# A change to a kernel

A Trainium2 kernel in Tile. Each change is traced through the code before it is run; then its result is given, and at the end why.

## The inputs

From the reference program:

~~~python
kernel_name = 'mk_adj_preln_d2_adj_64_8a1050'
~~~

The reference program's inputs, by name, type and shape:

~~~text
x: float32 [4096, 64]
adj: float32 [4096, 4096]
L0_gnn_weight: float32 [64, 64]
L0_gnn_bias: float32 [64]
L1_gnn_weight: float32 [64, 64]
L1_gnn_bias: float32 [64]
~~~

## The kernel

This version passes the check below. Parts that the changes do not touch are left out, as marked.

~~~python
import math
from contextlib import ExitStack
import numpy as np
import concourse.bass as bass
import concourse.tile as tile
from concourse import mybir
from concourse.masks import make_identity, make_lower_triangular
from concourse._compat import with_exitstack
F32 = mybir.dt.float32
BF16 = mybir.dt.bfloat16
F8 = mybir.dt.float8e4
AF = mybir.ActivationFunctionType
ALU = mybir.AluOpType
AX = mybir.AxisListType
PSUM = bass.MemoryType.PSUM
P = 128
LN_EPS = 1e-5
MIN_NORM = 1e-15
DEG_MIN = 1e-8
MAX_NEIGH = 100.0
CLIP2 = 2.0 * math.atanh(float(np.float32(1.0 - 1e-5)))
HALF_CLIP2 = float(np.float32(CLIP2 / 2.0))
CLIP2 = 2.0 * HALF_CLIP2
U_MIN = 2e-4
U_SLOPE = 2.0 * (2.0 / 3.0 - 8.0 / 15.0 * U_MIN)
Y_MIN = 2.0 ** -24
B_MIN = 1e-7
LN_SHIFT = 34
# ... lines 29 to 36 stand in the diff
    adj: bass.AP,
    w0: bass.AP,
    b0: bass.AP,
    w1: bass.AP,
    b1: bass.AP,
    out: bass.AP,
):
    nc = tc.nc
    N, D = x.shape
    NB = N // P
    SB = 4
    SW = SB * P
    NS = NB // SB
    DA = D + 2
    x_v = x.rearrange("(b p) c -> p b c", p=P)
    out_v = out.rearrange("(b p) c -> p b c", p=P)
    const = ctx.enter_context(tc.tile_pool(name="const", bufs=1))
    maskp = ctx.enter_context(tc.tile_pool(name="mask", bufs=1))
    vp = ctx.enter_context(tc.tile_pool(name="vp", bufs=1, space=bass.MemoryType.DRAM))
    nc.scalar.preload_act_table_set("natural_log_exp_and_others")
    ident = const.tile([P, P], F32, name="ident")
    make_identity(nc, ident)
    ones = const.tile([P, P], F32, name="ones")
    nc.vector.memset(ones, 1.0)
    shp_c = const.tile([P, 1], F32, name="shp_c")
    nc.vector.memset(shp_c, 0.5 * LN_SHIFT * LN2)
    shm_c = const.tile([P, 1], F32, name="shm_c")
    nc.vector.memset(shm_c, -0.5 * LN_SHIFT * LN2)
    low_c = const.tile([P, 1], F32, name="low_c")
    nc.vector.memset(low_c, U_SLOPE * U_MIN)
    one_deg = const.tile([P, D + 3], BF16, name="one_deg")
    nc.vector.memset(one_deg, 0.0)
    nc.vector.memset(one_deg[:, D + 2 : D + 3], 1.0)
    ident_b = const.tile([P, P], BF16, name="ident_b")
    nc.vector.tensor_copy(ident_b, ident)
    w0_sb = const.tile([D, D], F32, name="w0_sb")
    nc.scalar.dma_start(out=w0_sb, in_=w0)
    w1_sb = const.tile([D, D], F32, name="w1_sb")
    nc.scalar.dma_start(out=w1_sb, in_=w1)
    b0_sb = const.tile([P, D], F32, name="b0_sb")
    nc.scalar.dma_start(out=b0_sb, in_=b0.partition_broadcast(P))
    b1_sb = const.tile([P, D], F32, name="b1_sb")
    nc.scalar.dma_start(out=b1_sb, in_=b1.partition_broadcast(P))
    def cols(t, n=D):
        return t.unsqueeze(2).to_broadcast([t.shape[0], t.shape[1], n])
    def layernorm_relu(pool, xin, h, sq):
        mean = pool.tile([P, NB], F32, name="ln_mean")
        ve = pool.tile([P, NB], F32, name="ln_ve")
        r = pool.tile([P, NB], F32, name="ln_r")
        t = pool.tile([P, NB], F32, name="ln_t")
        nc.vector.tensor_reduce(mean, xin, AX.X, ALU.add)
        nc.vector.tensor_scalar(mean, mean, 1.0 / D, None, ALU.mult)
        nc.vector.tensor_tensor(h, xin, cols(mean), ALU.subtract)
        nc.scalar.activation(sq, h, AF.Square)
        nc.vector.tensor_reduce(ve, sq, AX.X, ALU.add)
        nc.vector.tensor_scalar(ve, ve, 1.0 / D, LN_EPS, ALU.mult, ALU.add)
        nc.scalar.activation(r, ve, AF.Ln)
        nc.scalar.activation(r, r, AF.Exp, scale=-0.5)
        nc.vector.tensor_tensor(t, r, r, ALU.mult)
        nc.vector.tensor_tensor(t, t, ve, ALU.mult)
        nc.vector.tensor_scalar(t, t, -0.5, 1.5, ALU.mult, ALU.add)
        nc.vector.tensor_tensor(r, r, t, ALU.mult)
        nc.vector.scalar_tensor_tensor(h, h, 0.0, cols(r), ALU.max, ALU.mult)
    masks = [maskp.tile([P, NB, SW], F8, name=f"mask{s}") for s in range(NS)]
    v_dram = vp.tile([N, D], F32, name="v_dram")
    with ExitStack() as l0:
        keep = l0.enter_context(tc.tile_pool(name="keep", bufs=1))
        hb = keep.tile([P, NB, DA + 1], F32, name="hb")
        lhs = keep.tile([DA, N], F32, name="lhs")
        bv = keep.tile([P, NB], F32, name="bv")
        ab = keep.tile([P, NB], F32, name="ab")
        rb = keep.tile([P, NB], F32, name="rb")
        sg = keep.tile([P, NB], F32, name="sg")
        nsg = keep.tile([P, NB], F32, name="nsg")
        kap = keep.tile([P, NB], F32, name="kap")
        with tc.tile_pool(name="prep", bufs=1) as prep, tc.tile_pool(
            name="prep_ps", bufs=2, space=PSUM
        ) as pps:
            xin = prep.tile([P, NB, D], F32, name="xin")
            nc.sync.dma_start(out=xin, in_=x_v)
            h = prep.tile([P, NB, D], F32, name="h")
            sq = prep.tile([P, NB, D], F32, name="sq")
            x2 = prep.tile([P, NB], F32, name="x2")
            layernorm_relu(prep, xin, h, sq)
            nc.scalar.activation(sq, h, AF.Square)
            nc.vector.tensor_reduce(x2, sq, AX.X, ALU.add)
            nc.vector.tensor_scalar(bv, x2, -1.0, 1.0, ALU.mult, ALU.add)
            nc.vector.tensor_scalar(ab, bv, -1.0, None, ALU.mult)
# ... lines 125 to 135 left out
            for g in range(NS):
                tp = pps.tile([P, SW], F32, name="tp")
# ... lines 138 to 140 left out
        adjp = l0.enter_context(tc.tile_pool(name="adjp", bufs=4))
# ... lines 142 to 145 left out
        fin = l0.enter_context(tc.tile_pool(name="fin", bufs=1))
        ps_u = l0.enter_context(tc.tile_pool(name="ps_u", bufs=2, space=PSUM))
        ps_a = l0.enter_context(tc.tile_pool(name="ps_a", bufs=2, space=PSUM))
        ps_g = l0.enter_context(tc.tile_pool(name="ps_g", bufs=2, space=PSUM))
        ps_m = l0.enter_context(tc.tile_pool(name="ps_m", bufs=2, space=PSUM))
# ... lines 151 to 156 left out
            tp = ps_m.tile([P, SW], F32, name="mi")
# ... lines 158 to 161 left out
            sp = ps_m.tile([P, SW], F32, name="mi")
# ... lines 163 to 174 left out
        def load(s, j):
            a_sb = adjp.tile([P, SB, P], F32, name="a_sb")
            nc.sync.dma_start(
                out=a_sb,
                in_=adj[bass.ts(s, SW), bass.ts(j, P)].rearrange("(b p) f -> p b f", p=P),
            )
            return a_sb
# ... lines 182 to 211 left out
        def transpose(t):
            a_ps = ps_a.tile([P, SW], BF16, name="a_ps")
            upper = t["a"].bitcast(BF16)
            for k in range(SB):
                nc.tensor.transpose(a_ps[:, bass.ts(k, P)], upper[:, k, 1 : 2 * P : 2], ident_b)
            nc.scalar.activation(masks[t["s"]][:, t["j"], :], a_ps, AF.Copy, saturate=False)
# ... lines 218 to 226 left out
            gs = fin.tile([DA + 1, SW], F32, name="gs")
            nc.scalar.copy(gs, gr["g"][0 : DA + 1, :])
            gp = ps_m.tile([P, SW], F32, name="mi")
# ... lines 230 to 234 left out
            kd = fin.tile([P, SB], F32, name="kd")
# ... lines 236 to 256 left out
            tp = ps_m.tile([P, SW], F32, name="mi")
            for k in range(SB):
                nc.tensor.transpose(tp[0:D, bass.ts(k, P)], tmp[:, k, :], ident)
            at = fin.tile([DA + 1, SW], F32, name="gs")
            nc.scalar.copy(at[0:D, :], tp[0:D, :])
            tr = ps_m.tile([P, SW], F32, name="mi")
# ... lines 263 to 277 left out
        tiles = [(s, j) for s in range(NS) for j in range(NB)]
        live = {}
# ... lines 280 to 302 left out
    l1 = ctx.enter_context(tc.tile_pool(name="l1", bufs=1))
    x1 = l1.tile([P, NB, D], F32, name="x1")
    sup = l1.tile([P, NB, 2 * D], BF16, name="sup")
    sup3 = l1.tile([P, NB, D], BF16, name="sup3")
    tri_f = l1.tile([P, P], F32, name="tri_f")
    make_lower_triangular(nc, tri_f, val=1.0, diag=False)
    nc.vector.scalar_tensor_tensor(tri_f, ident, -BIG, tri_f, ALU.mult, ALU.add)
    before = l1.tile([P, P], BF16, name="before")
    nc.vector.tensor_copy(before, tri_f)
    rest = l1.tile([P, P], BF16, name="rest")
    nc.vector.tensor_scalar(rest, tri_f, -1.0, 1.0, ALU.mult, ALU.add)
    w_c = l1.tile([P, 1], F32, name="w_c")
# ... lines 315 to 318 left out
    nc.gpsimd.iota(rows, pattern=[[P, NB]], base=0, channel_multiplier=1)
    with tc.tile_pool(name="mid", bufs=1) as mid, tc.tile_pool(name="mid2", bufs=2) as mid2, tc.tile_pool(
        name="mid_ps", bufs=2, space=PSUM
    ) as mps:
        nc.sync.dma_start(out=x1, in_=x_v)
        h = mid.tile([P, NB, D], F32, name="h1")
        sq = mid.tile([P, NB, D], F32, name="sq1")
        vn = mid.tile([P, NB], F32, name="vn")
        th = mid.tile([P, NB], F32, name="th")
        v_all = mid.tile([P, NB, D], F32, name="v_all")
        for b in range(NB):
            nc.gpsimd.indirect_dma_start(
                out=v_all[:, b, :],
                out_offset=None,
                in_=v_dram,
                in_offset=bass.IndirectOffsetOnAxis(ap=rows[:, b : b + 1], axis=0),
# ... lines 335 to 342 left out
        nc.vector.tensor_tensor(sq, v_all, cols(th), ALU.mult)
        nc.vector.tensor_tensor(x1, x1, sq, ALU.add)
        layernorm_relu(mid, x1, h, sq)
        for g in range(NS):
            bs = bass.ts(g, SB)
            tp = mps.tile([P, SW], F32, name="tp1")
            for k in range(SB):
                nc.tensor.transpose(tp[0:D, bass.ts(k, P)], h[:, g * SB + k, :], ident)
            ht = mid2.tile([D, SW], F32, name="ht")
            nc.scalar.copy(ht, tp[0:D, :])
            sp = mps.tile([P, SB, D], F32, name="sp1")
            for k in range(SB):
                nc.tensor.matmul(
                    sp[:, k, :], lhsT=ht[:, bass.ts(k, P)], rhs=w1_sb, start=True, stop=True
                )
            res = mid2.tile([P, SB, D], F32, name="res")
            nc.vector.tensor_copy(res, sp)
            parts = [sup[:, bs, 0:D], sup[:, bs, D : 2 * D], sup3[:, bs, :]]
            for n, part in enumerate(parts):
                nc.vector.tensor_copy(part, res)
                if n < 2:
                    nc.vector.tensor_tensor(res, res, part, ALU.subtract)
        nc.vector.tensor_tensor(x1, x1, b1_sb.unsqueeze(1).to_broadcast([P, NB, D]), ALU.add)
    wk = ctx.enter_context(tc.tile_pool(name="wk", bufs=8))
    fk = ctx.enter_context(tc.tile_pool(name="fk", bufs=2))
    def write(s, o_ps, pool):
        bs = bass.ts(s, SB)
        ot = fk.tile([P, SW], F32, name="ot")
        nc.scalar.mul(ot, o_ps, 2.0**W_SHIFT)
        rp = pool.tile([P, SW], F32, name=f"t{s % 4}")
        rpv = rp[:, 0 : SB * D].rearrange("p (k c) -> p k c", k=SB)
        for k in range(SB):
            nc.tensor.matmul(
                rpv[:, k, :], lhsT=ot[:, bass.ts(k, P)], rhs=pair, start=True, stop=True
            )
        o_sb = fk.tile([P, SB, D], F32, name="o_sb")
        nc.vector.tensor_tensor(o_sb, rpv, x1[:, bs, :], ALU.add)
        nc.sync.dma_start(out=out_v[:, bs, :], in_=o_sb)
    for half in range(2):
        with tc.tile_pool(name=f"ps_t{half}", bufs=1, space=PSUM) as ps_t, tc.tile_pool(
            name=f"ps_o{half}", bufs=1, space=PSUM
        ) as ps_o:
            groups = range(half * 4, half * 4 + 4)
            t_ps = {s: ps_t.tile([P, SW], F32, name=f"t{s % 4}") for s in groups}
            o_ps = {s: ps_o.tile([P, SW], F32, name=f"o{s % 4}") for s in groups}
            def gather(j, ws):
                for s, w in ws.items():
                    nc.tensor.matmul(
                        o_ps[s], lhsT=sup[:, j, :], rhs=w, start=(j == NB - 1), stop=(j == 0)
                    )
                for s, w in ws.items():
                    nc.tensor.matmul(
                        o_ps[s][0:D, :],
                        lhsT=sup3[:, j, :],
                        rhs=w,
                        start=False,
                        stop=(j == 0),
                        skip_group_check=True,
                    )
            with tc.manual_schedule():
                prev = None
                for j in reversed(range(NB)):
                    for s in groups:
                        nc.tensor.matmul(
                            t_ps[s],
                            lhsT=before,
                            rhs=masks[s][:, j, :],
                            start=(j == NB - 1),
                            stop=True,
                            skip_group_check=True,
                        )
                    if prev is not None:
                        gather(*prev)
                    ws = {}
                    for s in groups:
                        ws[s] = wk.tile([P, SW], BF16, name="w")
                        nc.scalar.activation(ws[s], t_ps[s], AF.Exp, bias=w_c, scale=-LN2)
                    if j:
                        for s in groups:
                            nc.tensor.matmul(
                                t_ps[s],
                                lhsT=rest,
                                rhs=masks[s][:, j, :],
                                start=False,
                                stop=False,
                                skip_group_check=True,
                            )
                    prev = (j, ws)
# ... lines 431 to 436 stand in the diff
    from concourse.bass_utils import run_bass_kernel_spmd as _run
    nc = _bacc.Bacc("TRN2", target_bir_lowering=False, num_devices=1)
    arrays, args = {}, []
    for name in _INS:
        a = np.ascontiguousarray(inputs[name])
        arrays[f"in_{name}"] = a
        args.append(
            nc.dram_tensor(f"in_{name}", a.shape, mybir.dt.from_np(a.dtype), kind="ExternalInput").ap()
        )
    args.append(nc.dram_tensor("out_0", (4096, 64), F32, kind="ExternalOutput").ap())
    with tile.TileContext(nc) as tc:
        kernel_body(tc, *args)
    r = _run(nc, [arrays], core_ids=[0])
    return r.results[0]["out_0"]
~~~

## The check

Each version is built for the chip and then run in the instruction-level simulator with its race detector on. The run must end, and the outputs must be finite and agree with the reference within bounds. A version can fail by a data race, a semaphore race, a deadlock, NaN or inf, wrong values, a read of memory that it has not written, or a refusal by the build. The simulator fills memory that was never written with NaN and refuses most reads of bytes that still belong to an earlier tile. Tile gives a tile its slot at its first write; tiles of one tag take their slots in the order in which the code first writes them, while other ready work may be reordered; a deadlock over slots is found when the kernel is built.

## Change 1, to the kernel above

~~~diff
--- before.py
+++ after.py
@@ -29,8 +29,23 @@
 LN2 = math.log(2.0)
 BIG = 128.0
 W_SHIFT = 26
+I32 = mybir.dt.int32
+F8W = mybir.dt.float8e5
+QB = 8
+GRP = 16
+CAND = 24
+ELL = 8
+EXTRA = 8
+TAILW = CAND - ELL + EXTRA
+SUB = 40
+REST = 64
+TB = 2
+MAXT = 3
+ROW1 = 4096.0
+W8_SHIFT = 15
+MAX_DEG = 30
 @with_exitstack
-def kernel_body(
+def dense_path(
     ctx: ExitStack,
     tc: tile.TileContext,
     x: bass.AP,
@@ -431,6 +446,688 @@
                 gather(*prev)
             for s in groups:
                 write(s, o_ps[s], ps_t)
+@with_exitstack
+def kernel_body(
+    ctx: ExitStack,
+    tc: tile.TileContext,
+    x: bass.AP,
+    adj: bass.AP,
+    w0: bass.AP,
+    b0: bass.AP,
+    w1: bass.AP,
+    b1: bass.AP,
+    out: bass.AP,
+):
+    nc = tc.nc
+    N, D = x.shape
+    NB = N // P
+    NQ = NB // QB
+    QR = QB * P
+    DT = D + 1
+    UC = 512
+    NU = N // UC
+    NG = N // GRP
+    GB = P // GRP
+    NSL = 2 * ELL + MAXT * TB
+    SB = 4
+    SW = SB * P
+    x_v = x.rearrange("(b p) c -> p b c", p=P)
+    out_v = out.rearrange("(b p) c -> p b c", p=P)
+    dram = ctx.enter_context(tc.tile_pool(name="dram", bufs=1, space=bass.MemoryType.DRAM))
+    tab_d = dram.tile([N, DT], F32, name="tab_d")
+    hp_d = dram.tile([N, 3 * DT], BF16, name="hp_d")
+    tl_d = [dram.tile([QB, P, TAILW], F32, name=f"tl_d{q}") for q in range(NQ)]
+    ta_d = [dram.tile([P, SUB], F32, name=f"ta_d{q}") for q in range(NQ)]
+    flag_d = dram.tile([1, 1], I32, name="flag_d")
+    def by_rows(t):
+        return t.rearrange("(b p) c -> p b c", p=P)
+    with ExitStack() as fast:
+        const = fast.enter_context(tc.tile_pool(name="const", bufs=1))
+        maskp = fast.enter_context(tc.tile_pool(name="mask", bufs=1))
+        nc.scalar.preload_act_table_set("natural_log_exp_and_others")
+        ident = const.tile([P, P], F32, name="ident")
+        make_identity(nc, ident)
+        ident_b = const.tile([P, P], BF16, name="ident_b")
+        nc.vector.tensor_copy(ident_b, ident)
+        shp_c = const.tile([P, 1], F32, name="shp_c")
+        nc.vector.memset(shp_c, 0.5 * LN_SHIFT * LN2)
+        shm_c = const.tile([P, 1], F32, name="shm_c")
+        nc.vector.memset(shm_c, -0.5 * LN_SHIFT * LN2)
+        w_c = const.tile([P, 1], F32, name="w_c")
+        nc.vector.memset(w_c, (W8_SHIFT - BIG) * LN2)
+        b0_sb = const.tile([P, D], F32, name="b0_sb")
+        nc.scalar.dma_start(out=b0_sb, in_=b0.partition_broadcast(P))
+        b1_sb = const.tile([P, D], F32, name="b1_sb")
+        nc.scalar.dma_start(out=b1_sb, in_=b1.partition_broadcast(P))
+        w0_sb = const.tile([D, D], F32, name="w0_sb")
+        nc.scalar.dma_start(out=w0_sb, in_=w0)
+        w1_sb = const.tile([D, D], F32, name="w1_sb")
+        nc.scalar.dma_start(out=w1_sb, in_=w1)
+        before = const.tile([P, P], BF16, name="before")
+        rest = const.tile([P, P], BF16, name="rest_b")
+        part_i = const.tile([P, 1], I32, name="part_i")
+        nc.gpsimd.iota(part_i, pattern=[[0, 1]], base=0, channel_multiplier=1)
+        grp_i = const.tile([P, 1], I32, name="grp_i")
+        nc.vector.tensor_scalar(grp_i, part_i, 4, None, ALU.logical_shift_right)
+        grp = const.tile([P, 1], F32, name="grp")
+        nc.vector.tensor_copy(grp, grp_i)
+        col8_i = const.tile([P, GB], I32, name="col8_i")
+        nc.gpsimd.iota(col8_i, pattern=[[1, GB]], base=0, channel_multiplier=0)
+        gm = const.tile([P, GB], F32, name="gm")
+        nc.vector.tensor_scalar(gm, col8_i, grp, None, ALU.is_equal)
+        pw_i = const.tile([P, 1], I32, name="pw_i")
+        nc.vector.tensor_scalar(pw_i, part_i, GRP - 1, None, ALU.bitwise_and)
+        nc.vector.tensor_scalar(pw_i, pw_i, 135, None, ALU.add)
+        nc.vector.tensor_scalar(pw_i, pw_i, 23, None, ALU.logical_shift_left)
+        pk = const.tile([P, GB], BF16, name="pk")
+        nc.vector.tensor_scalar(pk, gm, pw_i.bitcast(F32), None, ALU.mult)
+        gn = const.tile([1, 2 * NG], BF16, name="gn")
+        ones_r = const.tile([1, P], BF16, name="ones_r")
+        nc.vector.memset(ones_r, 1.0)
+        ones_c = const.tile([P, 1], F32, name="ones_c")
+        nc.vector.memset(ones_c, 1.0)
+        row_b = const.tile([P, 1], F32, name="row_b")
+        nc.vector.tensor_copy(row_b, part_i)
+        nc.vector.tensor_scalar(row_b, row_b, ROW1, ROW1 - 1.0, ALU.mult, ALU.add)
+        row128 = const.tile([P, P], F32, name="row128")
+        full = const.tile([P, NQ, 6], F32, name="full")
+        nc.vector.memset(full, 0.0)
+        bv = const.tile([P, NB], F32, name="bv")
+        kap = const.tile([P, NB], F32, name="kap")
+        srb = const.tile([P, NB], F32, name="srb")
+        deg = const.tile([P, NB], F32, name="deg")
+        ell_v = const.tile([P, NB, ELL], F32, name="ell_v")
+        ell_i = const.tile([P, NB, ELL], I32, name="ell_i")
+        tail_i = const.tile([P, NB, TB], I32, name="tail_i")
+        tail_r = const.tile([P, NB, TB], F32, name="tail_r")
+        acc = const.tile([P, NB, D], F32, name="acc")
+        nc.vector.memset(acc, 0.0)
+        def cols(t, n=D):
+            return t.unsqueeze(2).to_broadcast([t.shape[0], t.shape[1], n])
+        def layernorm_relu(pool, xin, h, sq):
+            nb = xin.shape[1]
+            mean = pool.tile([P, nb], F32, name="ln_mean")
+            ve = pool.tile([P, nb], F32, name="ln_ve")
+            r = pool.tile([P, nb], F32, name="ln_r")
+            t = pool.tile([P, nb], F32, name="ln_t")
+            nc.vector.tensor_reduce(mean, xin, AX.X, ALU.add)
+            nc.vector.tensor_scalar(mean, mean, 1.0 / D, None, ALU.mult)
+            nc.vector.tensor_tensor(h, xin, cols(mean), ALU.subtract)
+            nc.scalar.activation(sq, h, AF.Square)
+            nc.vector.tensor_reduce(ve, sq, AX.X, ALU.add)
+            nc.vector.tensor_scalar(ve, ve, 1.0 / D, LN_EPS, ALU.mult, ALU.add)
+            nc.scalar.activation(r, ve, AF.Ln)
+            nc.scalar.activation(r, r, AF.Exp, scale=-0.5)
+            nc.vector.tensor_tensor(t, r, r, ALU.mult)
+            nc.vector.tensor_tensor(t, t, ve, ALU.mult)
+            nc.vector.tensor_scalar(t, t, -0.5, 1.5, ALU.mult, ALU.add)
+            nc.vector.tensor_tensor(r, r, t, ALU.mult)
+            nc.vector.scalar_tensor_tensor(h, h, 0.0, cols(r), ALU.max, ALU.mult)
+        masks = [maskp.tile([P, NB + 1, QR], F8, name=f"mask{q}") for q in range(NQ)]
+        with tc.tile_pool(name="prep", bufs=1) as prep:
+            gn_i = prep.tile([1, 2 * NG], I32, name="gn_i")
+            nc.gpsimd.iota(gn_i, pattern=[[0, 2], [1, NG]], base=0, channel_multiplier=0)
+            nc.vector.tensor_copy(gn, gn_i)
+            row_i = prep.tile([P, P], I32, name="row_i")
+            nc.gpsimd.iota(row_i, pattern=[[1, P]], base=1, channel_multiplier=0)
+            nc.vector.tensor_copy(row128, row_i)
+            tri_f = prep.tile([P, P], F32, name="tri_f")
+            make_lower_triangular(nc, tri_f, val=1.0, diag=False)
+            nc.vector.scalar_tensor_tensor(tri_f, ident, -BIG, tri_f, ALU.mult, ALU.add)
+            nc.vector.tensor_copy(before, tri_f)
+            nc.vector.tensor_scalar(rest, tri_f, -1.0, 1.0, ALU.mult, ALU.add)
+            xin = prep.tile([P, NB, D], F32, name="xin")
+            nc.sync.dma_start(out=xin, in_=x_v)
+            tab = prep.tile([P, NB, DT], F32, name="tab")
+            sq = prep.tile([P, NB, D], F32, name="sq")
+            x2 = prep.tile([P, NB], F32, name="x2")
+            ab = prep.tile([P, NB], F32, name="ab")
+            sg = prep.tile([P, NB], F32, name="sg")
+            h = tab[:, :, 1:DT]
+            layernorm_relu(prep, xin, h, sq)
+            nc.scalar.activation(sq, h, AF.Square)
+            nc.vector.tensor_reduce(x2, sq, AX.X, ALU.add)
+            nc.vector.tensor_scalar(bv, x2, -1.0, 1.0, ALU.mult, ALU.add)
+            nc.vector.tensor_scalar(ab, bv, -1.0, None, ALU.mult)
+            nc.vector.scalar_tensor_tensor(ab, bv, B_MIN, ab, ALU.max, ALU.max)
+            nc.vector.reciprocal(ab, ab)
+            nc.vector.tensor_scalar(kap, bv, MIN_NORM, 0.5, ALU.max, ALU.mult)
+            nc.vector.tensor_tensor(kap, kap, ab, ALU.mult)
+            nc.vector.tensor_scalar(sg, bv, 0.0, 2.0, ALU.is_ge, ALU.mult)
+            nc.vector.scalar_tensor_tensor(srb, sg, -1.0, ab, ALU.add, ALU.mult)
+            nc.vector.tensor_copy(tab[:, :, 0], srb)
+            nc.sync.dma_start(out=by_rows(tab_d), in_=tab)
+            hp = prep.tile([P, NB, 3, DT], BF16, name="hp")
+            for n in range(3):
+                nc.vector.tensor_copy(hp[:, :, n, :], tab)
+                if n < 2:
+                    nc.vector.tensor_tensor(tab, tab, hp[:, :, n, :], ALU.subtract)
+            nc.sync.dma_start(out=by_rows(hp_d), in_=hp.rearrange("p b n c -> p b (n c)"))
+        adjp = fast.enter_context(tc.tile_pool(name="adjp", bufs=4))
+        gp = fast.enter_context(tc.tile_pool(name="gp", bufs=2))
+        blk = fast.enter_context(tc.tile_pool(name="blk", bufs=1))
+        blk2 = fast.enter_context(tc.tile_pool(name="blk2", bufs=2))
+        lst = fast.enter_context(tc.tile_pool(name="lst", bufs=1))
+        mid = fast.enter_context(tc.tile_pool(name="mid", bufs=1))
+        ps_a = fast.enter_context(tc.tile_pool(name="ps_a", bufs=2, space=PSUM))
+        ps_w = fast.enter_context(tc.tile_pool(name="ps_w", bufs=1, space=PSUM))
+        ps_t = fast.enter_context(tc.tile_pool(name="ps_t", bufs=1, space=PSUM))
+        ps_o = fast.enter_context(tc.tile_pool(name="ps_o", bufs=1, space=PSUM))
+        ps_s = fast.enter_context(tc.tile_pool(name="ps_s", bufs=1, space=PSUM))
+        ps_m = fast.enter_context(tc.tile_pool(name="ps_m", bufs=1, space=PSUM))
+        st = {}
+        def load(rb, n):
+            a_ps = ps_a.tile([P, 2, SB, P], BF16, name="a_ps")
+            for m in range(2):
+                a_sb = adjp.tile([P, UC], F32, name="a_sb")
+                c = 2 * n + m
+                nc.sync.dma_start(out=a_sb, in_=adj[bass.ts(rb, P), bass.ts(c, UC)])
+                upper = a_sb.bitcast(BF16)[:, 1 : 2 * UC : 2]
+                for k in range(SB):
+                    nc.tensor.transpose(a_ps[:, m, k, :], upper[:, bass.ts(k, P)], ident_b)
+            q, b = divmod(rb, QB)
+            nc.scalar.activation(
+                masks[q][:, 2 * SB * n : 2 * SB * n + 2 * SB, bass.ts(b, P)],
+                a_ps.rearrange("p m k f -> p (m k) f"),
+                AF.Copy,
+                saturate=False,
+            )
+        def pack(rb, n):
+            q, b = divmod(rb, QB)
+            if n == 0 and rb % 2 == 0:
+                st["words"] = ps_w.tile([P, 2, NG], F32, name="words")
+                nc.tensor.matmul(
+                    st["words"].rearrange("p k g -> p (k g)"), lhsT=ones_r, rhs=gn,
+                    start=True, stop=True,
+                )
+            words = st["words"]
+            for j in range(2 * SB * n, 2 * SB * n + 2 * SB):
+                nc.tensor.matmul(
+                    words[:, rb % 2, bass.ts(j, GB)],
+                    lhsT=masks[q][:, j, bass.ts(b, P)],
+                    rhs=pk,
+                    start=False,
+                    stop=True,
+                    skip_group_check=True,
+                )
+        def fetch_words(rb):
+            st["wsb"] = lst.tile([P, 2, NG], F32, name="wsb")
+            nc.scalar.copy(st["wsb"], st["words"])
+        def search(rb):
+            q, b = divmod(rb, QB)
+            if b == 0:
+                st["cand", q] = lst.tile([P, QB, CAND], F32, name="cand")
+            src = st["wsb"][:, rb % 2, :]
+            for r in range(CAND // 8):
+                top = st["cand", q][:, b, r * 8 : r * 8 + 8]
+                nc.vector.max(out=top, in_=src)
+                if r < CAND // 8 - 1:
+                    nc.vector.match_replace(
+                        out=src, in_to_replace=top, in_values=src, imm_value=0.0
+                    )
+        def ell_lists(rb):
+            q, b = divmod(rb, QB)
+            w = st["cand", q][:, b : b + 2, 0:ELL]
+            r2 = slice(rb, rb + 2)
+            ci = lst.tile([P, 2, ELL], I32, name="ci2")
+            e = lst.tile([P, 2, ELL], I32, name="e2")
+            kk = lst.tile([P, 2, ELL], F32, name="kk2")
+            t = lst.tile([P, 2, ELL], F32, name="t2")
+            nc.vector.tensor_copy(ci, w)
+            nc.vector.tensor_scalar(
+                ci, ci, NG - 1, 4, ALU.bitwise_and, ALU.logical_shift_left
+            )
+            nc.vector.tensor_scalar(e, w.bitcast(I32), 23, None, ALU.logical_shift_right)
+            nc.vector.tensor_scalar(kk, e, -134.0, None, ALU.add)
+            nc.vector.tensor_tensor(t, kk, ci, ALU.add)
+            nc.vector.scalar_tensor_tensor(ell_v[:, r2], kk, 0.0, t, ALU.is_gt, ALU.mult)
+            nc.vector.tensor_scalar(ell_i[:, r2], ell_v[:, r2], -1.0, 0.0, ALU.add, ALU.max)
+        def tail_split(q):
+            cand = st["cand", q]
+            fl = full[:, q, :]
+            bs = bass.ts(q, QB)
+            nc.vector.tensor_reduce(fl[:, 0:1], cand[:, :, CAND - 1], AX.X, ALU.max)
+            nc.vector.tensor_scalar(fl[:, 0:1], fl[:, 0:1], 1.0 / NG, None, ALU.mult)
+            NC = QB * CAND
+            scr = mid.tile([P, 6 * NC], F32, name="scr")
+            gf, e, p = (scr[:, n * NC : (n + 1) * NC].bitcast(I32) for n in range(3))
+            v3 = scr[:, 3 * NC :].rearrange("p (a n b) -> p a n b", a=QB, n=3)
+            w = cand.rearrange("p a b -> p (a b)")
+            nc.vector.tensor_copy(gf, w)
+            nc.vector.tensor_scalar(
+                gf, gf, NG - 1, 4, ALU.bitwise_and, ALU.logical_shift_left
+            )
+            kk = e.bitcast(F32)
+            t = p.bitcast(F32)
+            for n in range(3):
+                wi = w.bitcast(I32)
+                nc.vector.tensor_scalar(p, wi, 0x7F800000, None, ALU.bitwise_and)
+                nc.vector.tensor_scalar(e, wi, 23, None, ALU.logical_shift_right)
+                nc.vector.tensor_tensor(w, w, p.bitcast(F32), ALU.subtract)
+                nc.vector.tensor_scalar(kk, e, -134.0, None, ALU.add)
+                nc.vector.tensor_tensor(t, kk, gf, ALU.add)
+                nc.vector.scalar_tensor_tensor(
+                    v3[:, :, n, :],
+                    kk.rearrange("p (a b) -> p a b", a=QB),
+                    0.0,
+                    t.rearrange("p (a b) -> p a b", a=QB),
+                    ALU.is_gt,
+                    ALU.mult,
+                )
+            nc.vector.tensor_reduce(fl[:, 1:2], w, AX.X, ALU.max)
+            nc.vector.tensor_scalar(fl[:, 1:2], fl[:, 1:2], 1.0 / NG, None, ALU.mult)
+            ex = lst.tile([P, QB, EXTRA], F32, name="ex")
+            for b in range(QB):
+                nc.vector.max(
+                    out=ex[:, b, :], in_=v3[:, b, 1:3, :].rearrange("p a b -> p (a b)")
+                )
+            nc.vector.tensor_reduce(fl[:, 2:3], ex[:, :, EXTRA - 1], AX.X, ALU.max)
+            tl = lst.tile([P, QB, TAILW], F32, name="tl")
+            NL = CAND - ELL
+            first = v3[:, :, 0, ELL:CAND]
+            for dst, v in ((tl[:, :, 0:NL], first), (tl[:, :, NL:TAILW], ex)):
+                nc.vector.tensor_scalar(dst, v, row_b, None, ALU.add)
+                nc.vector.scalar_tensor_tensor(dst, v, 0.0, dst, ALU.is_gt, ALU.mult)
+            nc.sync.dma_start(out=tl_d[q].rearrange("b p e -> p b e"), in_=tl)
+            vf = v3.rearrange("p a n b -> p a (n b)")
+            nc.vector.tensor_scalar(vf, vf, 0.0, None, ALU.is_gt)
+            nc.vector.tensor_reduce(deg[:, bs], vf, AX.X, ALU.add)
+            nc.vector.tensor_reduce(fl[:, 3:4], deg[:, bs], AX.X, ALU.max)
+            nc.vector.tensor_scalar(fl[:, 3:4], fl[:, 3:4], 1.0 / MAX_DEG, None, ALU.mult)
+        def tail_first(q):
+            ti = lst.tile([P, 8 * TAILW], F32, name="ti")
+            nc.sync.dma_start(
+                out=ti, in_=tl_d[q].rearrange("b (g r) e -> (b g) (r e)", r=8)
+            )
+            ta = lst.tile([P, SUB], F32, name="ta")
+            for r in range(SUB // 8):
+                top = ta[:, r * 8 : r * 8 + 8]
+                nc.vector.max(out=top, in_=ti)
+                if r < SUB // 8 - 1:
+                    nc.vector.match_replace(
+                        out=ti, in_to_replace=top, in_values=ti, imm_value=0.0
+                    )
+            nc.vector.tensor_copy(full[:, q, 4:5], ta[:, SUB - 1 : SUB])
+            tac = lst.tile([P, 4, SUB // 4], F32, name="tac")
+            nc.vector.tensor_copy(tac, ta.rearrange("p (m k) -> p k m", k=4))
+            nc.sync.dma_start(out=ta_d[q], in_=tac.rearrange("p k m -> p (k m)"))
+        def tail_second(q):
+            M = SUB // 4
+            GW = P // 8
+            tb_i = lst.tile([4 * QB, GW * M], F32, name="tb_i")
+            src = ta_d[q].rearrange("(b g) (k m) -> k b g m", g=GW, k=4)
+            for k in range(4):
+                nc.sync.dma_start(
+                    out=tb_i[k * QB : (k + 1) * QB, :].rearrange("b (g m) -> b g m", g=GW),
+                    in_=src[k],
+                )
+            tb = lst.tile([4 * QB, REST], F32, name="tb")
+            for r in range(REST // 8):
+                top = tb[:, r * 8 : r * 8 + 8]
+                nc.vector.max(out=top, in_=tb_i)
+                if r < REST // 8 - 1:
+                    nc.vector.match_replace(
+                        out=tb_i, in_to_replace=top, in_values=tb_i, imm_value=0.0
+                    )
+            nc.vector.tensor_copy(full[0 : 4 * QB, q, 5:6], tb[:, REST - 1 : REST])
+            lt = ps_m.tile([REST, 4 * QB], F32, name="mi")
+            nc.tensor.transpose(lt, tb, ident[0 : 4 * QB, 0 : 4 * QB])
+            li = lst.tile([P, QB, TB], I32, name="li")
+            for n in range(2):
+                nc.vector.tensor_copy(
+                    li[n * 64 : n * 64 + 64],
+                    lt.rearrange("p (t n b) -> p n b t", t=TB, n=2)[:, n],
+                )
+            bs = bass.ts(q, QB)
+            nc.vector.tensor_scalar(tail_i[:, bs], li, N - 1, None, ALU.bitwise_and)
+            nc.vector.tensor_scalar(li, li, 12, None, ALU.logical_shift_right)
+            nc.vector.tensor_copy(tail_r[:, bs], li)
+        def fetch(u):
+            rb = u["ell"]
+            u["hi"] = hi = blk.tile([P, 2, D], F32, name="hi")
+            nc.sync.dma_start(out=hi, in_=by_rows(tab_d)[:, rb : rb + 2, 1:DT])
+            if u["tail"]:
+                t0, nt = u["tail"]
+                u["hr"] = hr = blk.tile([P, MAXT, 3 * DT], BF16, name="hr")
+                nc.sync.dma_start(out=hr[:, 0:nt, :], in_=by_rows(hp_d)[:, t0 : t0 + nt, :])
+        def gather(u):
+            rb = u["ell"]
+            g = u["g"] = gp.tile([P, NSL, DT], F32, name="g")
+            idx = [ell_i[:, rb + b, s : s + 1] for b in range(2) for s in range(ELL)]
+            if u["tail"]:
+                t0, nt = u["tail"]
+                idx += [tail_i[:, t0 + b, t : t + 1] for b in range(nt) for t in range(TB)]
+            for k, i in enumerate(idx):
+                nc.gpsimd.indirect_dma_start(
+                    out=g[:, k, :],
+                    out_offset=None,
+                    in_=tab_d,
+                    in_offset=bass.IndirectOffsetOnAxis(ap=i, axis=0),
+                )
+            u["ns"] = len(idx)
+        def tail_rows(u):
+            if not u["tail"]:
+                return
+            t0, nt = u["tail"]
+            nb = nt * TB
+            oh = u["oh"] = blk.tile([P, MAXT * TB, P], BF16, name="oh")
+            row = tail_r[:, t0 : t0 + nt].rearrange("p b t -> p (b t)")
+            nc.vector.tensor_tensor(
+                oh[:, 0:nb],
+                row128.unsqueeze(1).to_broadcast([P, nb, P]),
+                cols(row, P),
+                ALU.is_equal,
+            )
+            mp = ps_m.tile([P, MAXT * TB, P], BF16, name="mi")
+            for k in range(nb):
+                nc.tensor.transpose(mp[:, k, :], oh[:, k, :], ident_b)
+            mt = blk.tile([P, MAXT * TB, P], BF16, name="mt")
+            nc.scalar.copy(mt[:, 0:nb], mp[:, 0:nb])
+            sel = u["sel"] = ps_s.tile([P, MAXT * TB, DT], F32, name="sel")
+            for k in range(nb):
+                for n in range(3):
+                    nc.tensor.matmul(
+                        sel[:, k, :],
+                        lhsT=mt[:, k, :],
+                        rhs=u["hr"][:, k // TB, n * DT : n * DT + DT],
+                        start=(n == 0),
+                        stop=(n == 2),
+                    )
+        E2 = 2 * ELL
+        def differ(u):
+            g, rb, ns = u["g"], u["ell"], u["ns"]
+            d = u["d"] = blk.tile([P, NSL, DT], F32, name="d")
+            nc.vector.tensor_tensor(
+                d[:, 0:E2, 0:D].rearrange("p (b s) c -> p b s c", b=2),
+                g[:, 0:E2, 1:DT].rearrange("p (b s) c -> p b s c", b=2),
+                u["hi"].unsqueeze(2).to_broadcast([P, 2, ELL, D]),
+                ALU.subtract,
+            )
+            w = u["w"] = blk.tile([P, NSL], F32, name="w")
+            nc.vector.tensor_tensor(
+                w[:, 0:E2].rearrange("p (b s) -> p b s", b=2),
+                g[:, 0:E2, 0].rearrange("p (b s) -> p b s", b=2),
+                srb[:, rb : rb + 2].unsqueeze(2).to_broadcast([P, 2, ELL]),
+                ALU.mult,
+            )
+            if ns > E2:
+                sel = u["sel"][:, 0 : ns - E2]
+                nc.vector.tensor_tensor(
+                    d[:, E2:ns, 0:D], g[:, E2:ns, 1:DT], sel[:, :, 1:DT], ALU.subtract
+                )
+                nc.vector.tensor_tensor(w[:, E2:ns], g[:, E2:ns, 0], sel[:, :, 0], ALU.mult)
+            rj = u["rj"] = blk.tile([P, NSL], F32, name="rj")
+            gj = g[:, 0:ns, 0]
+            nc.vector.scalar_tensor_tensor(rj[:, 0:ns], gj, -1.0, gj, ALU.mult, ALU.max)
+            nc.scalar.activation(g[:, 0:ns, 1:DT], d[:, 0:ns, 0:D], AF.Square)
+        def weigh(u, stage):
+            d, ns = u["d"], u["ns"]
+            if stage == 0:
+                for n in ("u", "q_", "r", "dd", "s2"):
+                    u[n] = blk.tile([P, NSL], F32, name=n)
+            w, rj, uu, qq, r, dd, s2 = (
+                u[n][:, 0:ns] for n in ("w", "rj", "u", "q_", "r", "dd", "s2")
+            )
+            if stage == 0:
+                d2 = d[:, 0:ns, D]
+                nc.vector.tensor_reduce(d2, u["g"][:, 0:ns, 1:DT], AX.X, ALU.add)
+                nc.vector.tensor_tensor(w, w, d2, ALU.mult)
+                nc.vector.scalar_tensor_tensor(uu, w, -1.0, w, ALU.mult, ALU.max)
+                nc.vector.tensor_scalar(dd, uu, U_MIN, -U_SLOPE, ALU.min, ALU.mult)
+                nc.vector.tensor_scalar(uu, uu, U_MIN, None, ALU.max)
+                nc.vector.tensor_scalar(s2, w, 0.0, 2.0, ALU.is_ge, ALU.mult)
+                nc.vector.scalar_tensor_tensor(qq, s2, -1.0, uu, ALU.add, ALU.add)
+                nc.vector.scalar_tensor_tensor(qq, qq, Y_MIN, uu, ALU.max, ALU.mult)
+                nc.scalar.activation(qq, qq, AF.Ln, scale=2.0 ** -LN_SHIFT)
+                nc.scalar.activation(r, qq, AF.Exp, bias=shm_c, scale=-0.5)
+                nc.scalar.activation(qq, qq, AF.Exp, bias=shp_c, scale=0.5)
+                nc.vector.tensor_scalar(s2, s2, -HALF_CLIP2, CLIP2, ALU.mult, ALU.add)
+            elif stage == 1:
+                nc.vector.tensor_tensor(uu, uu, qq, ALU.add)
+                nc.scalar.activation(uu, uu, AF.Ln, bias=1.0, scale=2.0)
+            else:
+                nc.vector.scalar_tensor_tensor(uu, uu, CLIP2, s2, ALU.min, ALU.max)
+                nc.vector.tensor_tensor(r, uu, r, ALU.mult)
+                nc.vector.scalar_tensor_tensor(r, dd, U_SLOPE * U_MIN, r, ALU.add, ALU.add)
+                nc.vector.tensor_tensor(r, r, rj, ALU.mult)
+        def total(u):
+            d, rb, ns, r, s = u["d"], u["ell"], u["ns"], u["r"], u["g"]
+            q, b = divmod(rb, QB)
+            if b == 0:
+                st["y", q] = blk2.tile([P, QB, DT], F32, name="y")
+            if ns > E2:
+                t0, nt = u["tail"]
+                mr = blk.tile([P, MAXT * TB, P], F32, name="mr")
+                nc.vector.tensor_tensor(
+                    mr[:, 0 : nt * TB], u["oh"][:, 0 : nt * TB], cols(r[:, E2:ns], P), ALU.mult
+                )
+                ag = u["ag"] = ps_s.tile([P, MAXT * TB, DT], F32, name="sel")
+                for k in range(nt * TB):
+                    nc.tensor.matmul(
+                        ag[:, k // TB, :], lhsT=mr[:, k, :], rhs=d[:, E2 + k, :],
+                        start=(k % TB == 0), stop=(k % TB == TB - 1),
+                    )
+            re = r[:, 0:E2]
+            nc.vector.scalar_tensor_tensor(
+                re, ell_v[:, rb : rb + 2].rearrange("p b s -> p (b s)"), 0.0, re,
+                ALU.is_gt, ALU.mult,
+            )
+            nc.vector.tensor_tensor(s[:, 0:E2], d[:, 0:E2], cols(re, DT), ALU.mult)
+            nc.vector.tensor_reduce(
+                st["y", q][:, b : b + 2, :],
+                s[:, 0:E2].rearrange("p (b s) c -> p b c s", b=2),
+                AX.X,
+                ALU.add,
+            )
+        def total_tail(u):
+            if u["tail"]:
+                t0, nt = u["tail"]
+                q, b = divmod(t0, QB)
+                y = st["y", q][:, b : b + nt, :]
+                nc.vector.tensor_tensor(y, y, u["ag"][:, 0:nt], ALU.add)
+        def product(src, w_sb, dst):
+            for g in range(QB // SB):
+                tp = ps_m.tile([P, SW], F32, name="mi")
+                for k in range(SB):
+                    nc.tensor.transpose(tp[0:D, bass.ts(k, P)], src[:, g * SB + k, :], ident)
+                ht = mid.tile([D, SW], F32, name="ht")
+                nc.scalar.copy(ht, tp[0:D, :])
+                sp = ps_m.tile([P, SB, D], F32, name="mi")
+                for k in range(SB):
+                    nc.tensor.matmul(
+                        sp[:, k, :], lhsT=ht[:, bass.ts(k, P)], rhs=w_sb, start=True, stop=True
+                    )
+                dst(g, sp)
+        def middle(q, stage):
+            bs = bass.ts(q, QB)
+            y = st["y", q]
+            v = y[:, :, 0:D]
+            if stage == 0:
+                scr = mid.tile([P, 6 * QB * CAND], F32, name="scr")
+                hq, xq = (
+                    scr[:, n * QB * D : (n + 1) * QB * D].rearrange("p (b c) -> p b c", b=QB)
+                    for n in range(2)
+                )
+                st["hq"], st["xq"] = hq, xq
+                nc.sync.dma_start(out=hq, in_=by_rows(tab_d)[:, bs, 1:DT])
+                nc.sync.dma_start(out=xq, in_=x_v[:, bs, :])
+                kd = mid.tile([P, QB], F32, name="kd")
+                ka = mid.tile([P, QB], F32, name="ka")
+                nc.vector.tensor_scalar(kd, deg[:, bs], DEG_MIN, None, ALU.max)
+                nc.vector.reciprocal(kd, kd)
+                nc.vector.tensor_tensor(kd, kd, kap[:, bs], ALU.mult)
+                nc.vector.tensor_tensor(ka, kd, bv[:, bs], ALU.mult)
+                nc.vector.tensor_tensor(kd, kd, y[:, :, D], ALU.mult)
+                nc.vector.tensor_tensor(v, v, cols(ka), ALU.mult)
+                nc.vector.tensor_tensor(hq, hq, cols(kd), ALU.mult)
+                nc.vector.tensor_tensor(v, v, hq, ALU.subtract)
+            elif stage == 1:
+                hq = st["hq"]
+                def add_b0(g, sp):
+                    nc.vector.tensor_tensor(
+                        hq[:, bass.ts(g, SB), :],
+                        sp,
+                        b0_sb.unsqueeze(1).to_broadcast([P, SB, D]),
+                        ALU.add,
+                    )
+                product(v, w0_sb, add_b0)
+            elif stage == 2:
+                hq, xq = st["hq"], st["xq"]
+                vn = mid.tile([P, QB], F32, name="vn")
+                th = mid.tile([P, QB], F32, name="th")
+                nc.scalar.activation(v, hq, AF.Square)
+                nc.vector.tensor_reduce(vn, v, AX.X, ALU.add)
+                nc.vector.tensor_scalar(vn, vn, MIN_NORM * MIN_NORM, None, ALU.max)
+                nc.scalar.activation(vn, vn, AF.Sqrt)
+                nc.scalar.activation(th, vn, AF.Tanh)
+                nc.vector.reciprocal(vn, vn)
+                nc.vector.tensor_tensor(th, th, vn, ALU.mult)
+                nc.vector.tensor_tensor(hq, hq, cols(th), ALU.mult)
+                nc.vector.tensor_tensor(xq, xq, hq, ALU.add)
+                layernorm_relu(mid, xq, hq, v)
+            else:
+                hq, xq = st["hq"], st["xq"]
+                sup = st["sup", q] = blk2.tile([P, QB, 3 * D], BF16, name="sup")
+                def split(g, sp):
+                    gs = bass.ts(g, SB)
+                    res = v[:, gs, :]
+                    nc.vector.tensor_copy(res, sp)
+                    for n in range(3):
+                        part = sup[:, gs, n * D : n * D + D]
+                        nc.vector.tensor_copy(part, res)
+                        if n < 2:
+                            nc.vector.tensor_tensor(res, res, part, ALU.subtract)
+                product(hq, w1_sb, split)
+                nc.vector.tensor_tensor(
+                    xq, xq, b1_sb.unsqueeze(1).to_broadcast([P, QB, D]), ALU.add
+                )
+                nc.vector.tensor_tensor(acc[:, bs, :], acc[:, bs, :], xq, ALU.add)
+        def ranks(p, j):
+            if j == NB - 1:
+                st["t", p] = ps_t.tile([P, 2, SW], F32, name="t")
+            t = st["t", p]
+            if j < NB - 1:
+                for n in range(2):
+                    nc.tensor.matmul(
+                        t[:, n, :], lhsT=rest, rhs=masks[p][:, j + 1, bass.ts(n, SW)],
+                        start=False, stop=False, skip_group_check=True,
+                    )
+            for n in range(2):
+                nc.tensor.matmul(
+                    t[:, n, :], lhsT=before, rhs=masks[p][:, j, bass.ts(n, SW)],
+                    start=(j == NB - 1), stop=True, skip_group_check=True,
+                )
+            nc.scalar.activation(
+                masks[p].bitcast(F8W)[:, j + 1, :],
+                t.rearrange("p n c -> p (n c)"),
+                AF.Exp,
+                bias=w_c,
+                scale=-LN2,
+                saturate=False,
+            )
+        def collect(q, p, n):
+            o = ps_o.tile([P, 2, 3 * D], F32, name="o")
+            for k in range(2):
+                for j in range(QB):
+                    nc.tensor.matmul(
+                        o[:, k, :],
+                        lhsT=masks[p].bitcast(F8W)[:, q * QB + j + 1, bass.ts(2 * n + k, P)],
+                        rhs=st["sup", q][:, j, :],
+                        start=(j == 0),
+                        stop=(j == QB - 1),
+                    )
+            red = lst.tile([P, 2, D], F32, name="red")
+            nc.vector.tensor_reduce(
+                red, o.rearrange("p k (n c) -> p k c n", n=3), AX.X, ALU.add
+            )
+            a = acc[:, p * QB + 2 * n : p * QB + 2 * n + 2, :].rearrange("p k c -> p (k c)")
+            nc.vector.scalar_tensor_tensor(
+                a, red.rearrange("p k c -> p (k c)"), 2.0**-W8_SHIFT, a, ALU.mult, ALU.add
+            )
+        def write(p, n):
+            b = p * QB + n * SB
+            nc.sync.dma_start(out=out_v[:, b : b + SB, :], in_=acc[:, b : b + SB, :])
+        plan = []
+        def at(when, fn, *args):
+            plan.append((when, len(plan), fn, args))
+        T0, TL = 6.0, 8.6
+        def loaded(rb):
+            return T0 + TL * (rb + 1)
+        for rb in range(NB):
+            for n in range(NU // 2):
+                t = T0 + TL * (rb + n / 4)
+                at(t, load, rb, n)
+                at(t + TL / 4 * 1.3, pack, rb, n)
+            if rb % 2:
+                at(loaded(rb) + 1.0, fetch_words, rb)
+                at(loaded(rb) + 2.0, search, rb - 1)
+                at(loaded(rb) + 4.2, search, rb)
+                at(loaded(rb) + 5.0, ell_lists, rb - 1)
+        for q in range(NQ):
+            t = loaded(q * QB + QB - 1) + 6.0
+            at(t, tail_split, q)
+            at(t + 12.0, tail_first, q)
+            at(t + 20.0, tail_second, q)
+        tails = {4: (0, 3), 5: (3, 3), 6: (6, 2)}
+        for q in range(1, NQ):
+            for n, (b, m) in enumerate(((0, 3), (3, 3), (6, 2))):
+                tails[4 + 3 * q + n] = (q * QB + b, m)
+        units = [{"ell": 2 * n, "tail": tails.get(n)} for n in range(NB // 2)]
+        t = 46.0
+        ready = {}
+        for n, u in enumerate(units):
+            start = max(t, loaded(u["ell"] + 1) + 6.0)
+            took = 1.26 * (E2 + (u["tail"][1] * TB if u["tail"] else 0))
+            t = start + took
+            at(start + 3.5 if n else 0.0, fetch, u)
+            at(start, gather, u)
+            at(t - 3.0, tail_rows, u)
+            at(t + 2.5, differ, u)
+            at(t + 5.0, weigh, u, 0)
+            at(t + 9.0, weigh, u, 1)
+            at(t + 10.5, weigh, u, 2)
+            at(t + 11.5, total, u)
+            at(t + 14.5, total_tail, u)
+            if u["tail"] and (u["tail"][0] + u["tail"][1]) % QB == 0:
+                q = u["tail"][0] // QB
+                for s in range(4):
+                    at(t + 15.0 + 3.0 * s, middle, q, s)
+                ready[q] = t + 27.0
+        made = {}
+        t = loaded(QB - 1) + 4.0
+        for p in range(NQ):
+            t = max(t, loaded(p * QB + QB - 1) + 4.0)
+            for j in reversed(range(NB)):
+                at(t, ranks, p, j)
+                t += 2.0
+            made[p] = t + 2.0
+        pairs = sorted(
+            (max(ready[q], made[p]), q, p) for q in range(NQ) for p in range(NQ)
+        )
+        t = 0.0
+        left = {p: NQ for p in range(NQ)}
+        for when, q, p in pairs:
+            t = max(t, when)
+            left[p] -= 1
+            for n in range(QB // 2):
+                at(t, collect, q, p, n)
+                t += 1.6
+                if left[p] == 0 and n % 2:
+                    at(t, write, p, n // 2)
+        with tc.manual_schedule():
+            for _, _, fn, args in sorted(plan, key=lambda e: e[:2]):
+                fn(*args)
+        fm = mid.tile([P, 1], F32, name="fm")
+        nc.vector.tensor_reduce(fm, full, AX.XY, ALU.max)
+        nc.vector.tensor_scalar(fm, fm, 1.0, None, ALU.is_ge)
+        fp = ps_m.tile([P, 1], F32, name="mi")
+        nc.tensor.matmul(fp[0:1, :], lhsT=fm, rhs=ones_c, start=True, stop=True)
+        fi = mid.tile([1, 1], I32, name="fi")
+        nc.vector.tensor_copy(fi, fp[0:1, :])
+        nc.sync.dma_start(out=flag_d, in_=fi)
+    full_lists = nc.values_load(flag_d[0:1, 0:1])
+    with tc.If(full_lists > 0):
+        dense_path(tc, x, adj, w0, b0, w1, b1, out)
 _INS = ["x", "adj", "L0_gnn_weight", "L0_gnn_bias", "L1_gnn_weight", "L1_gnn_bias"]
 def kernel(**inputs):
     import concourse.bacc as _bacc
~~~

### Trace

1. Hunks in order.
 - Constants: `QB=8`, `CAND=24`, `ELL=8`, `TAILW=24`, `SUB=40`, `REST=64`, `TB=2`, `MAXT=3`. The old body is renamed `dense_path`.
 - New `kernel_body`: DRAM tiles `tab_d`, `hp_d`, `tl_d`, `ta_d`, `flag_d`; const tiles; four `masks` of [128, 33, 1024] fp8; prep.
 - Stage functions `load` to `write`, with pools `adjp`, `gp`, `blk`, `blk2`, `lst`, `mid` and six PSUM pools.
 - A timed `plan`, issued under `manual_schedule`.
 - A flag reduced to DRAM, then `tc.If(full_lists > 0)` around `dense_path`.

2. SBUF bytes per partition, rounded to 32.
 - const: 7648 without `acc`, plus 8192, is 15840. masks: 4·33·1024 = 135168. Running 151008.
 - adjp 8192 (159200). gp 2·5728 (170656).
 - blk: 512+1184+1536+1536+5728+672+3072 = 14240 (184896).
 - blk2: 2·2080+2·3072 = 10304 (195200).
 - lst: 2048+768+256+256+768+768+160+160+640+256+64+512 = 6656 (201856).
 - mid: 4608+2048+about 320 = 6976 (208832).
 - The Trainium skill's SBUF page gives about 208 KiB = 212992 usable. About 4 KiB remain. `prep` (about 42 KiB) is closed before the later pools open, and `dense_path` opens its pools after `fast` closes.

3. PSUM banks: `a_ps` 2048 B ×2 = 2; `words` 2·256·4 = 1; `t` 4096 B = 2; `o` 1536 B = 1; `sel` 6·65·4 = 1560 B = 1; `mi` 1. Total 8, which fits exactly. Each matmul output stays in one bank: `t[:, n, :]` is exactly one.

4. Do the packed words stay exact? `pw_i` is (p&15)+135 shifted by 23, so `pk` holds 2^(8+(p&15)) in the partition's group column. The matmul with `gn` starts the bank with g in 0..255, and `pack` adds with `start=False`, touching bits the start matmul set over all 512 columns. The sum is below 2^24, so fp32 is exact. In `ell_lists`, exponent 135+i minus 134 gives i+1, and adding 16g gives index+1. An empty group has a word below 256, hence `kk`≤0 and value 0; its index is clamped to 0 by `ALU.max`. Offsets stay in 0..4095.

5. Word slots. `words` has one buffer. `pack(rb,3)` runs at loaded(rb)+0.645, `fetch_words` at +1.0, the next even block's first pack at +2.795. Nothing touches the old tile after the new first write. `wsb` is read at +2.0 and +4.2 and rewritten at +18.2. `cand` of q is last altered by `tail_split` at loaded(8q+7)+6; the next `cand` is written at +19.2. Closed.

6. Does `ranks` overwrite mask bytes still needed? At j=31 it reads column 31 and writes column 32. At j=30 it first reads column 31 with `rest`, then column 30, then writes 31. At j=0 it reads 1 and 0 and writes 1. `pack` of group p ends at loaded(8p+7)+0.645 and `ranks` starts at or after +4.0. `collect` reads `q * QB + j + 1`, that is 1..32, all written. Closed.

7. Values: `before` has diagonal −128 and `rest` diagonal 129, so their sum is 1 everywhere. A neighbour gets 2^(15−rank), at most 32768 in e5; a non-neighbour gets at most 2^−113, zero in fp8. Degree 30 or more raises the flag. `2.0**-W8_SHIFT` restores the scale. Dense's `w_c` value is left out, so the two scales cannot be compared.

8. Unit times, by hand: t starts at 46; ends are 66.16, 86.32, 106.48, 126.64, then 154.36, 182.08, 207.28; units 7..9: 235.0, 262.72, 287.92; 10..12: 315.64, 343.36, 368.56; 13..15: 396.28, 424.0, 449.2. `tail_second` runs at 100.8, 169.6, 238.4, 307.2; the tail gathers begin at 126.64, 207.28, 287.92, 368.56. Each tail list precedes its gather.

9. One-buffer tags between units. `hi`: read at t+2.5, next fetched at t+3.5, one unit of margin but correctly ordered. `d`: t+2.5 to t+11.5, next at least 20 later. `sel`: t−3 to t+2.5, then `ag` in the same tag t+11.5 to t+14.5, next `sel` at t'−3, at least t+22. `oh`, `r` likewise. `g` has two buffers and is last used at t+11.5, while the second-next gather starts at least t+20.

10. Is `scr` a deadlock? `middle` holds it over four stages: 222.28–231.28, 302.92–311.92, 383.56–392.56, 464.2–473.2. `tail_split` writes a new one at 80.8, 149.6, 218.4, 287.2. None falls inside a held range, so no cycle.

11. `y` (2 buffers) is first written at 77.7, 165.9, 274.2, 380.1; `y[0]` ends at 231.28 and `y[1]` at 311.92. `sup` 0 is used by `collect(0, 3)` from 351.2 to about 357.6, and `sup` 2 is first written at 392.56. `sup` 1 ends near 364 and `sup` 3 starts at 473.2. `t` goes group by group. `mi` is written and drained inside each function: `tp` copied before `sp`. Closed.

12. Tail encoding: `row_b` plus index+1 is 4096(p+1)+index, below 2^20. `lt` column t·16+n·8+b matches partitions k·8+b with k = 2t+n. Unused slots decode to row 0, which matches none of `row128` (1..128), so `oh` is zero and `sel` is a written zero. `w` is then 0, `uu` is raised to `U_MIN`, and logs stay finite; `mr` is zero. The PSUM read at partitions 0–63 written to 64–127 starts on quadrant boundaries.

13. Never-written reads: `d[..., D]` is filled by `tensor_reduce` in stage 0 before `total`; `full` is memset, since column 5 covers only 32 partitions; `acc` is memset. All partial views are cut to `ns` or `nt`. The `hr` fetch covers 0:nt, and `k // TB` stays below nt.

14. Operands: VectorE takes at most one PSUM tensor in `differ`, `total_tail` and `add_b0`. GpSimd touches only SBUF and DRAM. The `sel` and `o` groups share a bank, but each closes before the next start, so the skill's warning that `first_mm` clears the whole bank's bits costs nothing.

15. Maths: numerator (1−|x|²)(y−x) − d2·x corresponds to `ka`=kd·bv and `kd`·y[D], where y[D] sums r·d2. This holds. Output: `write(p, n//2)` follows the last collect of its own row blocks, and `ready[p]` precedes that, so `xq` is already in `acc`. If lists overflow, the flag is at least 1 and the dense route recomputes `out`.

16. Weighing: no fault was found on the printed lines. Left uncertain are the DRAM `values_load`, `dense_path` under an If, and about 4 KiB of SBUF margin. The riskiest access is the in-place rank write into `masks`, closed by reading `masks[p][:, j + 1, ...]` before writing it. A pass is forecast.

Verdict before the run: it passes the check (chance of passing: 73 in 100).

### Result

The version passed the check.

## Why change 1 passed

A near version deadlocked:

~~~text
DeadlockException: Deadlock detected!
Tile hi_750 (needed by I-751, InstDMACopy from kernel.py::788) is waiting for a slot of tag 'hi' (without tag= or offset=, a tile's tag is its name) of pool 'blk' (bufs=1); all of that tag's slots are held by hi_236.
If the tiles on a line above must be live at the same time, raise bufs= for their tag or give some of them another tag.
  line 1144, in kernel: with tile.TileContext(nc) as tc:
~~~

From that version to this one:

~~~diff
--- before.py
+++ after.py
@@ -38,5 +38,5 @@
 EXTRA = 8
 TAILW = CAND - ELL + EXTRA
-SUB = 32
+SUB = 40
 REST = 64
 TB = 2
@@ -639,5 +639,5 @@
                 nc.tensor.matmul(
                     st["words"].rearrange("p k g -> p (k g)"), lhsT=ones_r, rhs=gn,
-                    start=True, stop=False,
+                    start=True, stop=True,
                 )
             words = st["words"]
@@ -902,5 +902,5 @@
                     mr[:, 0 : nt * TB], u["oh"][:, 0 : nt * TB], cols(r[:, E2:ns], P), ALU.mult
                 )
-                ag = u["ag"] = ps_m.tile([P, MAXT, DT], F32, name="mi")
+                ag = u["ag"] = ps_s.tile([P, MAXT * TB, DT], F32, name="sel")
                 for k in range(nt * TB):
                     nc.tensor.matmul(
@@ -1080,5 +1080,5 @@
             took = 1.26 * (E2 + (u["tail"][1] * TB if u["tail"] else 0))
             t = start + took
-            at(start - 20.0 if n else 0.0, fetch, u)
+            at(start + 3.5 if n else 0.0, fetch, u)
             at(start, gather, u)
             at(t - 3.0, tail_rows, u)
@@ -1100,5 +1100,5 @@
             for j in reversed(range(NB)):
                 at(t, ranks, p, j)
-                t += 2.5
+                t += 2.0
             made[p] = t + 2.0
         pairs = sorted(
~~~

The most fragile place is the single `hi` slot of `blk` (`bufs=1`). `differ(n)` reads `u["hi"]` at t+2.5, and `fetch(n+1)` writes the next `hi` at `start + 3.5`. Since `start = max(t, ...)`, the fetch always sorts at least 1.0 after that read. For units 0 and 1, `differ` is at 66.16+2.5 = 68.66 and the fetch at 69.66. `hr` is safe too: `tail_rows` reads it at t−3, before the next fetch.

The near version had `at(start - 20.0 if n else 0.0, fetch, u)`. Unit 1's fetch then falls at 46.16, 22.5 before the read that frees the slot. Inside `tc.manual_schedule()` the sorted plan is the code order on each engine, so the new tile's first write, waiting for the slot, holds up the `adj` loads behind it on `nc.sync`; these feed the `search` calls that stand ahead of the old tile's last reader, `differ`, on VectorE, and neither can go on. The message names this tag and pool: `hi_750` waits while `hi_236` holds the only slot. That these are units 1 and 0 is likely; the message does not give the units.

The rule comes from the message and the stated check: slots are taken at first write, in code order. The failure was found while building, so no program reached a chip.

The trace in hindsight. The forecast was right. Step 9 decided it: "read at t+2.5, next fetched at t+3.5" is the exact ordering the near version broke. It did not list `hr`, whose last read at t−3 also precedes the next fetch.

Step 2 is false in one figure: `prep` "about 42 KiB". Its tiles sum to 41152 bytes, about 40.2 KiB; the later total of 208832 recounts correctly.

Steps 8, 10 and 11 recount correctly. Step 16 ranked the mask rewrite as riskiest, though the `hi` margin is the one a near version broke.

The pass settles, for the build and simulator, the doubts over SBUF space, `values_load` and the conditional. Whether the dense branch ran is not shown. Step 7 left dense's `w_c` open because its line is left out.

To carry over. When a prefetch is moved in a hand-ordered Tile schedule, compare its issue time with the last read of the previous tile of that tag. With `bufs=1` the new first write must come after that read wherever the read needs, by data or by its engine's order, anything that stands behind the write on its engine.
